# A change to a kernel

A Trainium2 kernel in raw Bass. Each change is traced through the code before it is run; then its result is given, and at the end why.

## The inputs

From the reference program:

~~~python
kernel_name = 'mk_adaln_ffn_d2_seqx_r4_59dd1c'
~~~

The reference program's inputs, by name, type and shape:

~~~text
x: float32 [8, 256, 512]
itok_Bx257_0_4111: int32 [8, 257]
itok_B_37_3939: int32 [8]
itok_B_0_6: int32 [8]
L0_cond_Wq: float32 [512, 512]
L0_cond_Wk: float32 [256, 512]
L0_cond_Wv: float32 [256, 512]
L0_cond_Wo: float32 [512, 512]
L0_cond_q_norm_scale: float32 [64]
L0_cond_k_norm_scale: float32 [64]
L0_cond_k_blocks: float32 [4112, 4, 16, 64]
L0_cond_v_blocks: float32 [4112, 4, 16, 64]
L0_ffn_gate_w: float32 [8, 512]
L0_ffn_W: float32 [512, 512]
L0_ffn_atoms: float32 [64, 4096]
L0_ffn_expert_atom_weights: float32 [8, 64]
L0_ffn_importance: float32 [8, 4096]
L0_ffn_mask_idx: int32 [4096]
L1_cond_W: float32 [512, 512]
L1_cond_A: float32 [8, 16, 512]
L1_cond_Bm: float32 [8, 512, 16]
L1_cond_scalings: float32 [8]
L1_ffn_gate_w: float32 [512, 8]
L1_ffn_fc1_w: float32 [8, 512, 512]
L1_ffn_fc1_b: float32 [8, 512]
L1_ffn_fc2_w: float32 [8, 512, 512]
L1_ffn_fc2_b: float32 [8, 512]
L1_ffn_alpha: float32 [8]
~~~

## The kernel

This version passes the check below. Parts that the changes do not touch are left out, as marked.

~~~python
import itertools
import numpy as np
import concourse.bass as bass
from concourse import mybir
from contextlib import ExitStack
F32 = mybir.dt.float32
BF16 = mybir.dt.bfloat16
I32 = mybir.dt.int32
ALU = mybir.AluOpType
ACT = mybir.ActivationFunctionType
AX = mybir.AxisListType.X
P = 128
NB, T, D = 8, 256, 512
N = NB * T
NT = N // P
KC = D // P
NH, NG, HD = 8, 4, 64
# ... lines 18 to 20 left out
WIN = 256
NJ = 2 * WIN
NC = NJ // P
KW = WIN + P
# ... lines 25 to 29 left out
NE = 8
NS = 4096
ST = NS // P
NTILE = (2 * N + NE * (P - 1)) // P
PAIRS = (NTILE + 1) // 2
FULL = 24
FP, REST = FULL // 2, NTILE - FULL
BOTH, LAST = (0, 1), tuple(range(NTILE - 2 * (PAIRS - 1)))
# ... lines 38 to 41 left out
DX = D + 4
DG = D + NE
RANK = 16
BIG = 1e30
KD = NG * HD
HEADS = (0, 2, 1, 3, 4, 6, 5, 7)
def words(region, off, dims, dt=F32, parts=P):
    n = int(np.prod(dims))
    a = region[0:parts, off:off + n]
    if dt != F32:
        a = a.bitcast(dt)
    if len(dims) == 1:
        return a
    names = "abcd"[:len(dims)]
    return a.rearrange(f"p ({' '.join(names)}) -> p {' '.join(names)}",
                       **{c: int(d) for c, d in zip(names[1:], dims[1:])})
def program(nc, d):
    ctx = ExitStack()
    with ctx:
# ... lines 61 to 67 left out
        R2 = sb("R2", [P, 16384])
        R3 = sb("R3", [P, NT * DX])
        R4 = sb("R4", [P, NT * DX])
        zero = words(R1, 0, [2048])
        wq = words(R1, 2048, [KC, D])
        tabq_a = words(R1, 4096, [NT, HD])
        tabq_b = words(R1, 5120, [NT, HD])
        rq_a = words(R1, 6144, [D])
        rq_b = words(R1, 6656, [D])
        sq_q = [words(R2, 5120 + D // 2 * s, [D // 2], BF16) for s in range(2)]
# ... lines 78 to 80 left out
        table_bc = words(R3, 0, [BLK + NB * NBLK + 24], I32)
        hits = words(R3, 2112, [NC, 3, NB * SW])
        jrow_i = words(R3, 6500, [NJ], I32)
        win = words(R3, 7012, [NB, SB])
        eqk = words(R3, 7276, [NB, 9])
        tmp9 = words(R3, 7348, [NB, 9])
        wr_blk = words(R3, 7420, [NB, SW])
# ... lines 88 to 95 stand in the diff
        tabk_b = words(R2, 6912, [NT, HD])
        imp = words(R2, 5632, [ST, NE])
        wgt = words(R2, 15872, [ST, NE + 1])
        eaw = words(R2, 8480, [P], F32, NE)
        ang = words(R2, 8960, [NT, HD // 2])
        ang2 = words(R2, 9472, [NT, HD // 2])
        xt = [words(region, base, [KC, 4 * P]) for region, base in ((R2, 10752), (R1, 8192), (R1, 10240))]
        kv_out = [words(R2, base, [D]) for base in (12800, 13312, 4096, 4608)]
        rk_a = words(R2, 13824, [KD])
        rk_b = words(R2, 14080, [KD])
        nrm = [words(R2, 14336 + KD * s, [KD]) for s in range(2)]
        sq = [words(R2, base, [KD]) for base in (14848, 15104, 5120, 5376)]
        sin_t = words(R2, 15360, [NT, HD // 2])
        cos_t = words(R2, 15872, [NT, HD // 2])
        k_t = [words(R2, 1024 * s, [2, NJ]) for s in range(2)]
        q_in = words(R2, 2048, [2, D])
        q_t = [words(R2, 3072 + 1024 * s, [4, T]) for s in range(2)]
        msk_s = [words(R2, 12800 + KW * s, [KW]) for s in range(4)]
        prob = [words(R2, 5888 + KW * s, [KW]) for s in range(4)]
        prob_t = [words(R2, base, [4, NJ // P - 1, P]) for base in (7424, 14336)]
        mask = words(R2, 8960, [2, KW])
        beyond = words(R2, 9728, [NJ])
        o_t = [words(R2, base, [KC, P]) for base in (10240, 15872)]
        stage = [words(R2, 10752 + 1024 * s, [1024]) for s in range(2)]
        w_o = words(R4, 0, [KC, DG])
        w0_t = words(R4, KC * DG, [KC, D])
        kv = [words(R4, KC * DG + 2048 + 2048 * s, [NC, D]) for s in range(2)]
        m_w = words(R1, 0, [KC, NE, D])
        a_rows = words(R3, 0, [NT, DX])
        xs_in = [words(R3, base, [DX]) for base in (0, DX, 2056, 2056 + DX)]
        xs_t = [words(R3, 1032 + 512 * s, [KC, P]) for s in range(2)]
        h_t = [words(R3, 2056 + 512 * s, [KC, P]) for s in range(2)]
        y_sb = [words(R3, 3088 + 512 * s, [D]) for s in range(2)]
        fc1_s = [words(R3, 4112 + 2048 * s, [KC, D]) for s in range(2)]
        yb = [words(R4, 512 * s, [D]) for s in range(2)]
        fc1 = words(R2, 0, [KC, NE, D])
        fc2 = words(R1, 0, [KC, NE, D])
        b2_bc = words(R4, 4096, [NE, D])
        x_row = [words(R3, 512 * s, [D]) for s in range(2)]
        y1 = [words(R3, 1024 + 512 * s, [D]) for s in range(2)]
        x1 = [words(R3, 3072 + 512 * s, [D]) for s in range(2)]
        x1_t = [words(R3, 4096 + 512 * s, [KC, P]) for s in range(2)]
        xa_t = [words(R3, 5120 + 128 * s, [P]) for s in range(2)]
        w1_t = words(R3, 5376, [KC, DG])
        lora_a = words(R3, 5376 + KC * DG, [KC, P])
        lora_b = sb("lora_b", [P, DG])
        zrow = sb("zrow", [P, DX])
        end_i = sb("end_i", [P, NE], I32)
        x2_rows = words(R4, 0, [NT, DX])
        ident = sb("ident", [P, P])
# ... lines 146 to 148 left out
        masks = sb("masks", [P, (KW + NJ) // 2])
        band = words(masks, 0, [KW // 2], BF16)
        jrow = words(masks, KW // 2, [NJ // 2], BF16)
        gate0 = sb("gate0", [P, KC, NE])
        gate1 = sb("gate1", [P, KC, NE])
        w1_g = sb("w1_g", [P, KC, NE])
# ... lines 155 to 157 left out
        lo = sb("lo", [P, NB])
# ... lines 159 to 169 left out
        gains = sb("gains", [P, 2, HD])
        inv_f = sb("inv_f", [P, HD // 2])
# ... lines 172 to 234 left out
        ex_r = edge[:].rearrange("p a b c -> p (a b c)")[:, 0:2 * PAIRS]
        row_i = sb("row_i", [P, NTILE], I32)
        tile_io = sb("tile_io", [P, REST])
        rest_c = [words(region, base, [REST, 2 * NE]) for region, base in ((R4, KC * DG + 2048), (R3, 3088))]
        rest_m = [words(region, base, [REST, 2 * NE]) for region, base in ((R4, KC * DG + 2304), (R3, 3344))]
        ps = ctx.enter_context(nc.psum_tensor("ps", [P, 8, 512], F32))
        rows_d = nc.dram_tensor("rows", [ROWS, DX], F32, kind="Internal").ap()
        def bank(b, dims=None):
# ... lines 243 to 246 left out
            a = ps[:, b, 0:n]
            if len(dims) == 1:
                return a
# ... lines 250 to 256 stand in the diff
        S2 = {}
        for name in ("mstage kvd kvc "
                     "l_tx l_xt l_mm l_ye l_st k_in k_tx k_xt k_w k_m1 k_hg k_m2 k_ye k_yb k_st "
                     "c_in c_x1 c_tx c_xt c_xa c_xe c_h c_x2 c_g c_st").split():
            S2[name] = sem2(name)
        S4 = {name: [sem(f"{name}_{i}") for i in range(4)] for name in ("x_in", "p1k", "l_in")}
# ... lines 263 to 265 left out
        USES = {"open": ("p0", "q0"),
                "first": ("q1", "p0", "ct0", "p1", "ct1", "q0", "k0", "k1"),
                "mid": ("a0", "q1", "h0", "p0", "a1", "p1", "h1", "q0", "k0", "k1", "rt"),
                "last": ("a0", "q1", "h0", "a1", "h1", "rt", "a2"),
                "after": ("h2", "rt")}
        NO, NF, NM, NL = (len(USES[k]) for k in ("open", "first", "mid", "last"))
        def uses(B):
            kind = "open" if B < 0 else "first" if B == 0 else "mid" if B < NB - 1 else "last" if B < NB else "after"
            base = 0 if B < 0 else NO if B == 0 else NO + NF + NM * (min(B, NB - 1) - 1) + (NL if B == NB else 0)
            return {x: base + n for n, x in enumerate(USES[kind])}
# ... lines 276 to 279 left out
        def zero_ends(eng, n, experts):
            eng.wait_ge(S["r_end"], n)
            for e in experts:
                end = eng.value_load(end_i[0:1, e:e + 1], min_val=0, max_val=ROWS - P * NE)
                eng.dma_start(rows_d[bass.ds(end, P), :], zrow[:]).then_inc(S["zrows"], 16)
        @block.sync
        def _(sp):
# ... lines 287 to 305 left out
            chunked = "(k p) n -> p k n"
# ... lines 307 to 309 left out
            sp.dma_start(wq, d["wqkv_t"].rearrange(chunked, p=P)[:, :, 0:D]).then_inc(S["w_q"], 16)
# ... lines 311 to 317 left out
            def zero_cells(n):
                sp.dma_start(mb[:, 2048 * n:2048 * (n + 1)], zero).then_inc(S["zdone"], 16)
            for t in range(NT):
                sp.wait_ge(S["p1o"], t + 1)
                sp.dma_start(np_v[:, t, :], kv_out[t % 4]).then_inc(S4["p1k"][t % 4], 16)
                if t == 0:
                    sp.dma_start(gate0[:], d["gate0_t"].rearrange(chunked, p=P)).then_inc(S["raw_dma"], 16)
# ... lines 325 to 338 stand in the diff
            a0, x0, a1 = (d[n].rearrange("(c p a) n -> c p (a n)", c=NB, p=P) for n in ("acc0", "x", "acc1"))
            mst = d["m_buf"][0:CELLS, :].rearrange("(k p r) e -> p k (r e)", k=KC, p=P)
            def fetch_m(m):
# ... lines 342 to 344 left out
            sp.wait_ge(S["s_dot"], 1)
            sp.wait_ge(S["pre_w"], 2)
            for k in range(KC):
                for x in range(2):
                    row = HD * (4 * (k // 2) + 2 * x + k % 2)
                    sp.dma_start(w_o[HD * x:HD * (x + 1), k, 0:D], d["wo_t"][row:row + HD, :]).then_inc(S["att_w"], 16)
            sp.dma_start(w0_t, d["w0_t"].rearrange(chunked, p=P)).then_inc(S["att_w"], 16)
            sp.wait_ge(S["s_pv"], 1)
            for n in range(2, 8):
# ... lines 354 to 359 stand in the diff
                for m in range(4 * b - 18, 4 * b - 16) if b in (5, 6) else (10, 11) if b == 7 else ():
                    sp.wait_ge(S["m_done"], m - 1)
                    fetch_m(m)
# ... lines 363 to 366 left out
                if b in (1, 2):
                    e = 4 * (b - 1)
                    sp.dma_start(xs_end[:, e:e + 4, :], zero[:, 0:DX].unsqueeze(1).broadcast_to([P, 4, DX])).then_inc(S["zdone"], 16)
                if b == 4:
                    sp.wait_ge(S["mscat"], 16 * ST)
# ... lines 372 to 402 left out
            with sp.Fori(0, FP // 2 - 1) as h:
# ... lines 404 to 406 left out
            sp.wait_ge(S["zrows"], 16 * NE)
            with sp.Fori(FP // 2 - 1, PAIRS // 2 - 2) as h:
                rows0(2 * h, 0)
                rows0(2 * h + 1, 2)
            rows0(PAIRS - 4, 0)
            rows0(PAIRS - 3, 2, LAST)
# ... lines 413 to 421 left out
            def x_io(c0, c1):
                with sp.Fori(c0, c1) as i:
# ... lines 424 to 440 left out
            with sp.Fori(0, FP - 1) as i:
                rows1(i)
            sp.wait_ge(S["q_ok"], 2)
            sp.wait_ge(S["zrows"], 32 * NE)
            with sp.Fori(FP - 1, PAIRS - 2) as i:
                rows1(i)
            rows1(PAIRS - 2, LAST)
        @block.gpsimd
        def _(po):
            po.iota(iot[:, 0:32], [[1, 32]], base=0, channel_multiplier=0)
            po.iota(iot[:, 32:33], [[0, 1]], base=0, channel_multiplier=1)
            po.iota(tile_ii, [[1, REST]], base=FULL, channel_multiplier=0)
            po.iota(jrow_i, [[1, NJ]], base=-WIN, channel_multiplier=0)
            po.memset(ident[:], 0.0)
# ... lines 455 to 457 left out
            po.affine_select(out=ident[:], in_=ident[:], compare_op=ALU.not_equal, fill=1.0, base=0,
# ... lines 459 to 467 left out
            po.affine_select(out=tri[:], in_=tri[:], compare_op=ALU.is_gt, fill=0.0, base=0,
                             pattern=[[1, P]], channel_multiplier=-1)
            po.affine_select(out=band[:], in_=band[:], compare_op=ALU.is_gt, fill=1.0, base=0,
                             pattern=[[1, KW]], channel_multiplier=-1)
            po.drain()
            po.affine_select(out=band[:], in_=band[:], compare_op=ALU.is_ge, fill=1.0, base=WIN,
                             pattern=[[-1, KW]], channel_multiplier=1)
            po.drain().then_inc(S["consts"], 1)
            chunked = "(k p) n -> p k n"
# ... lines 477 to 481 left out
            def inverse_roots(src, out, k):
                x, y, t = nw_x[:, 0:k], nw_y[:, 0:k], nw_t[:, 0:k]
                step(po.tensor_scalar(x, src, 1.0 / HD, RMS_EPS, ALU.mult, ALU.add))
# ... lines 485 to 498 left out
            def old_rows(b):
                for c in range(2):
                    col = c * NB + b
                    po.indirect_dma_start(out=kv[b % 2][:, c, :], out_offset=None, in_=d["kv_pool"],
                                          in_offset=bass.IndirectOffsetOnAxis(ap=old_idx[:, col:col + 1], axis=0)
                                          ).then_inc(S2["kvc"][b % 2], 16)
            def new_rows(b):
                po.wait_ge(S["idx_n"], 1 if b < 2 else 2 if b < 5 else 3)
                for c in (2, 3):
                    col = c * NB + b
                    po.indirect_dma_start(out=kv[b % 2][:, c, :], out_offset=None, in_=d["new_kv"],
                                          in_offset=bass.IndirectOffsetOnAxis(ap=new_idx[:, col:col + 1], axis=0)
# ... lines 511 to 515 left out
            def over_rows(b):
                po.wait_ge(S2["kvc"][b % 2], 32 * (b // 2 + 1))
                for c in range(2):
                    col = c * NB + b
                    po.indirect_dma_start(out=kv[b % 2][:, c, :], out_offset=None, in_=d["new_kv"],
                                          in_offset=bass.IndirectOffsetOnAxis(ap=new_idx[:, col:col + 1], axis=0),
# ... lines 522 to 526 left out
            def cells(t):
                if t:
                    po.wait_ge(S["mscat"], 16 * t)
                po.indirect_dma_start(out=d["m_buf"],
                                      out_offset=bass.IndirectOffsetOnAxis(ap=cell_i[:, t:t + 1], axis=0),
                                      in_=tot[:, t, :], in_offset=None, compute_op=ALU.add
                                      ).then_inc(S["mscat"], 16)
# ... lines 534 to 542 left out
            po.wait_ge(S["delta"], 1)
# ... lines 544 to 547 left out
            po.wait_ge(S["cell_ok"], 1)
            po.wait_ge(S["zdone"], 16 * 9)
# ... lines 550 to 575 left out
            po.wait_ge(S["zdone"], 16 * 11)
            for b in (NB - 2, NB - 1):
                po.wait_ge(S["r_slot"], b + 1)
                for t in (2 * b, 2 * b + 1):
                    if t == NT - 1:
                        po.wait_ge(S["e_row"], 2)
# ... lines 582 to 612 left out
        def _(pe):
            def chunks(out, lhs, rhs, first=True, last=True):
                for k in range(KC):
                    m = pe.matmul(out, lhs(k), rhs(k), start=(k == 0 and first), stop=(k == KC - 1 and last))
                return m
            def turn4(out, src):
# ... lines 619 to 625 stand in the diff
                    pe.wait_ge(S4["x_in"][t // 4], 16)
                wait(pe, S["kv_nr"], t - 7)
                chunks(ps[:, t % 8, :], lambda k: xt[t // 4 % 3][:, k, t % 4 * P:(t % 4 + 1) * P], lambda k: wkv[:, k, :]).then_inc(S["kv_mm"], 1)
            bk, bc = S["bk"], S["bc"]
            def turn_k4(out, s, p):
                for c in range(NC):
                    m = pe.transpose(out[:, c * P:(c + 1) * P], kv[s][:, c, p * P:(p + 1) * P], ident[:])
                return m
            def queries(t, b):
                pe.wait_ge(S["xq"], 16 * (t // 2) + 16)
                return chunks(ps[:, b, :], lambda k: xq[:, k, t % 2 * P:(t % 2 + 1) * P], lambda k: wq[:, k, :])
            def project_q(at, t):
                wait(pe, bc, at[f"p{t % 2}"])
                queries(t, 0).then_inc(bk, 1)
            def turn_q(at, t):
                qt = t % 2
                pe.wait_ge(S["q_rp"], t + 1)
                wait(pe, bc, at[f"q{qt}"])
                turn4(ps[:, 0, :], q_in[:, qt, :]).then_inc(bk, 1)
            def turn_k(at, p, s):
                wait(pe, bc, at[f"k{p}"])
                turn_k4(ps[:, 0, :], s, p).then_inc(bk, 1)
            def dots(B, j, s):
                wait(pe, S["s_mx"], 16 * B + 2 * j - 2)
                for u in (2 * j, 2 * j + 1):
                    qt, h = u // NH, HEADS[u % NH]
                    g = h // 2
                    base, p, jj = 64 * (g % 2), g // 2, (g // 2) * 2 + h % 2
                    pe.matmul(ps[:, 2 + u % 4, 0:KW], q_t[s][base:base + 64, jj, qt * P:(qt + 1) * P],
                              k_t[s][base:base + 64, p, qt * P:qt * P + KW], start=True, stop=True).then_inc(S["s_dot"], 1)
            def turn_p(B, u):
                wait(pe, S["s_sc"], 16 * B + u + 1)
                wait(pe, S["s_pe"], 16 * B + u - 1)
                for c in range(3):
                    m = pe.transpose(ps[:, 6 + u % 2, c * P:(c + 1) * P], prob[u % 4][:, c * P:(c + 1) * P], ident[:])
                m.then_inc(S["s_pt"], 1)
            def mix(B, m, s):
# ... lines 663 to 666 left out
                for c in range(3):
                    for x in range(2):
                        g = NG + 2 * (m % 2) + x
                        n = pe.matmul(ps[HD * x:HD * (x + 1), 1, KC // 2 * P * (m % 2):KC // 2 * P * (m % 2 + 1)].rearrange("p (i q) -> p i q", q=P),
                                      kv[s][:, qt + c, g * HD:(g + 1) * HD], prob_t[m % 2][:, x::2, c, :], start=(c == 0), stop=(c == 2))
                n.then_inc(S["s_pv"], 1)
            def half(x, b):
                lo, hi = (0, D // 2) if x[0] == "a" else (D // 2, DG)
                return chunks(ps[:, b, 0:hi - lo], lambda k: o_t[int(x[1]) % 2][:, k, :], lambda k: w_o[:, k, lo:hi])
            def project(at, x, outs):
                wait(pe, S["s_ot"], outs)
                wait(pe, bc, at[x])
                half(x, 0).then_inc(bk, 1)
            at_v = atoms.rearrange("a (p t) -> a t p", t=ST)
            def cell_deltas():
                pe.wait_ge(S["pre_c"], 1)
# ... lines 683 to 686 left out
                        m = pe.matmul(ps[64 * y:64 * y + 64, 6 + y, t * NE:(t + 1) * NE], at_v[64 * y:64 * y + 64, t, :],
                                      eaw_t[64 * y:64 * y + 64, :], start=True, stop=True)
                m.then_inc(S["delta"], 1)
            def cell_sums(at, x):
# ... lines 691 to 696 stand in the diff
            def count(at, n):
                wait(pe, S["r_sel"], n)
                wait(pe, bc, at["rt"])
                sel = selb16[:].rearrange("p t e -> p (t e)")
                pe.matmul(ps[:, 0, 0:2 * NE], tri[:], sel, start=True, stop=True)
                pe.matmul(ps[:, 0, 2 * NE:4 * NE], ones[:], sel, start=True, stop=True).then_inc(bk, 1)
            def gates0():
                pe.wait_ge(S["pre_c"], 1)
# ... lines 705 to 717 stand in the diff
                    if j == 0 and first:
                        pe.wait_ge(bc, uses(-1)["q0"] + 1)
                        pe.wait_ge(S["o_kc"], 2)
                        pe.wait_ge(S["q_rp"], 2)
                    elif j == 0:
                        pe.wait_ge(bc, uses(B - 1)["k1"] + 1)
                        if B == 1:
                            pe.wait_ge(S["att_w"], 16 * (2 * KC + 1))
                    if j == NH // 2:
                        pe.wait_ge(bc, at["q1"] + 1)
# ... lines 728 to 732 left out
                    if j == 2 and not last:
                        project_q(at, 2 * B + 2)
                    if j == 4 and not last:
                        project_q(at, 2 * B + 3)
                    if j == 4 and last:
                        project(at, "h1", 2 * B)
                    if j == 6 and not last:
                        turn_q(at, 2 * B + 2)
                    if j == 7 and not last:
                        turn_k(at, 1, 1 - s)
# ... lines 743 to 750 stand in the diff
                        if u >= 0 or not first:
                            turn_p(B if u >= 0 else B - 1, u % 16)
                    if j == 1 and not first:
# ... lines 754 to 764 left out
                    if j == 6 and not last:
# ... lines 766 to 769 left out
                    if j == 7 and last:
                        project(at, "a2", 2 * B + 1)
            opening = uses(-1)
            pe.wait_ge(S["w_q"], 16)
            pe.wait_ge(S["kv_nr"], NT - 6)
            pe.wait_ge(S["eaw_ok"], 1)
            pe.transpose(ps[:, 1, 192:192 + NE], eaw, ident[0:NE, 0:NE]).then_inc(S["pre_w"], 1)
# ... lines 777 to 783 stand in the diff
            pe.wait_ge(S2["kvd"][0], 64)
            for p in range(2):
                turn_k4(ps[:, 3 + p, :], 0, p).then_inc(S["o_k"], 1)
            periods(pe, period)
            at = uses(NB)
            for u in (14, 15):
                turn_p(NB - 1, u)
            project(at, "h2", 2 * NB - 1)
            mix(NB - 1, 3, 1)
# ... lines 793 to 799 stand in the diff
                pe.wait_ge(load, landed)
                wait(pe, done[s], i)
                turn4(ps[:, s, :], x).then_inc(turned[s], 1)
# ... lines 803 to 806 left out
            def layer0(h, odd, now, after):
                i = 2 * h + odd
                es = [pe.value_load(ex_i[0:1, bass.ds(2 * i + s, 1)], min_val=0, max_val=NE - 1) for s in now]
                for s in now:
                    pe.wait_ge(S2["l_xt"][s], i + 1)
                    wait(pe, S2["l_ye"][s], i)
                    chunks(ps[:, 2 + s, :], lambda k: xs_t[s][:, k, :], lambda k: m_w[:, k, es[s], :]
                           ).then_inc(S2["l_mm"][s], 1)
                    if s in after:
# ... lines 816 to 821 stand in the diff
            pe.wait_ge(S["q_ok"], 1)
            with pe.Fori(FP // 2, PAIRS // 2 - 1) as h:
                layer0(h, 0, BOTH, BOTH)
# ... lines 825 to 830 stand in the diff
                pe.wait_ge(S2["c_x1"][s], i + 1)
                wait(pe, S2["c_xt"][s], i)
                turn4(ps[:, s, :], x1[s]).then_inc(S2["c_tx"][s], 1)
# ... lines 834 to 839 left out
            def linear(i, first, more):
                for s in range(2):
# ... lines 842 to 845 left out
                    chunks(ps[:, 2 + s, 0:P], lambda k: lora_a[:, k, :], lambda k: x1_t[s][:, k, :]).then_inc(S2["c_xa"][s], 1)
                for s in range(2):
                    wait(pe, S2["c_x2"][s], i)
                    chunks(ps[:, 4 + s, 0:D // 2], lambda k: x1_t[s][:, k, :], lambda k: w1_t[:, k, 0:D // 2], last=False)
# ... lines 850 to 852 left out
                    pe.matmul(ps[:, 4 + s, 0:D // 2], xa_t[s], lora_b[:, 0:D // 2], start=False, stop=True).then_inc(S2["c_h"][s], 1)
                    chunks(ps[:, 6 + s, 0:DG - D // 2], lambda k: x1_t[s][:, k, :], lambda k: w1_t[:, k, D // 2:DG], last=False)
                    pe.matmul(ps[:, 6 + s, 0:DG - D // 2], xa_t[s], lora_b[:, D // 2:DG], start=False, stop=True
# ... lines 856 to 858 left out
            for s in range(2):
                turn_x1(0, s)
            linear(0, True, True)
# ... lines 862 to 871 stand in the diff
            def layer1(i, now, after):
                es = [pe.value_load(ex_i[0:1, bass.ds(2 * i + s, 1)], min_val=0, max_val=NE - 1) for s in now]
                for s in now:
# ... lines 875 to 877 left out
                    for c in range(KC):
                        m = chunks(ps[:, 2 + s, c * P:(c + 1) * P], lambda k: fc1_s[s][:, k, c * P:(c + 1) * P],
# ... lines 880 to 883 left out
                for s in now:
                    pe.wait_ge(S2["k_hg"][s], i + 1)
                    wait(pe, S2["k_yb"][s], i)
                    chunks(ps[:, 6 + s, :], lambda k: h_t[s][:, k, :], lambda k: fc2[:, k, es[s], :]
# ... lines 888 to 893 stand in the diff
            with pe.Fori(FP, PAIRS - 2) as i:
                layer1(i, BOTH, BOTH)
            layer1(PAIRS - 2, BOTH, LAST)
            layer1(PAIRS - 1, LAST, ())
        @block.scalar
        def _(ac):
            chunked = "(k p) n -> p k n"
            ac.dma_start(wkv, d["wqkv_t"].rearrange(chunked, p=P)[:, :, D:2 * D]).then_inc(S["w_kv"], 16)
# ... lines 902 to 913 left out
            def squares(t):
                ac.wait_ge(S["kv_mm"], t + 1)
                wait(ac, S["rst"], 2 * (t // 2) - 2)
                for h in range(NG):
                    c = ac.activation(sq[t % 4][:, h * HD:(h + 1) * HD], ps[:, t % 8, h * HD:(h + 1) * HD], ACT.Square, accum_out=ss[:, t % 4, h:h + 1])
                c.then_inc(S["kv_sq"], 1)
            def scaled(t):
# ... lines 921 to 925 left out
                for h in range(NG):
                    ac.activation(nrm[t % 2][:, h * HD:(h + 1) * HD], ps[:, t % 8, h * HD:(h + 1) * HD], ACT.Copy, scale=rstd[:, t % 4, h:h + 1])
                wait(ac, S4["p1k"][t % 4], 16 * (t // 4))
                ac.activation(kv_out[t % 4][:, KD:D], ps[:, t % 8, KD:D], ACT.Copy).then_inc(S["kv_nr"], 1)
            for t in range(2):
                squares(t)
            for n in range(NT // 2):
# ... lines 933 to 935 left out
                if n == NT // 2 - 1:
                    ac.wait_ge(S["pre_w"], 1)
                    ac.activation(eaw_t[:], ps[:, 1, 192:192 + NE], ACT.Copy).then_inc(S["pre_c"], 1)
                for t in (2 * n, 2 * n + 1):
                    scaled(t)
            bk, bc = S["bk"], S["bc"]
            def copy_bank(b, dst):
                return ac.activation(dst, ps[:, b, :] if len(dst.shape) == 2 else ps[:, b, :].rearrange("p (a b) -> p a b", b=P),
                                     ACT.Copy)
            def out_of(use, dst):
                wait(ac, bk, use + 1)
                copy_bank(0, dst).then_inc(bc, 1)
            def squares_of(t, b):
                wait(ac, S["q_nw"], t // 2)
                for h in range(NH):
                    c = ac.activation(sq_q[t % 2][:, h * HD:(h + 1) * HD], ps[:, b, h * HD:(h + 1) * HD], ACT.Square,
                                      accum_out=ssq[:, t % 2 * NH + h:t % 2 * NH + h + 1])
                c.then_inc(S["q_ss"], 1)
            def squares_q(at, t):
                ac.wait_ge(bk, at[f"p{t % 2}"] + 1)
                squares_of(t, 0)
            def row_low(at, x, t):
                wait(ac, bk, at[x] + 1)
                ac.activation(a_rows[:, t, 0:D // 2], ps[:, 0, 0:D // 2], ACT.Copy).then_inc(bc, 1)
# ... lines 960 to 964 left out
            def evac(B, u):
                wait(ac, S["s_pt"], 16 * B + u + 1)
                wait(ac, S["s_pv"], 4 * B + u // 4 - 1)
                ac.activation(prob_t[u // 4 % 2][:, u % 4].rearrange(flat), ps[:, 6 + u % 2, 0:KW], ACT.Copy).then_inc(S["s_pe"], 1)
# ... lines 969 to 972 left out
            def o_out(B, qt, read):
                wait(ac, bk, read)
                wait(ac, S["s_pv"], 4 * B + 2 * qt + 2)
                copy_bank(1, o_t[qt].rearrange(flat)).then_inc(S["s_ot"], 1)
            def period(B, s, mid, first, last):
                at = uses(B)
                for j in range(NH):
                    if j == 1:
                        q_out(at, 1, s)
                    if j == 2 and not first:
                        o_out(B - 1, 1, uses(B - 1)["h1"] + 1 if B > 1 else 0)
# ... lines 984 to 987 left out
                    if j == 6 and not last:
                        q_out(at, 0, 1 - s)
                    if j == 7 and not last:
                        k_out(at, 1, 1 - s)
                    for u in (2 * j, 2 * j + 1):
                        expo(B, u)
                    if j == 0 and not first:
# ... lines 995 to 1003 stand in the diff
                        squares_q(at, 2 * B + 3)
                    if j == 6 and not last:
                        k_out(at, 0, 1 - s)
# ... lines 1007 to 1009 left out
            opening = uses(-1)
# ... lines 1011 to 1019 left out
            evac(NB - 1, 15)
            o_out(NB - 1, 1, uses(NB - 1)["h1"] + 1)
            ac.wait_ge(S["e_lg"], 1)
# ... lines 1023 to 1028 stand in the diff
            fc1_v = d["fc1"].rearrange("e (k p) n -> p k e n", p=P)
            def load_fc(dst, src, m, pieces, signal):
                k, n = m // pieces, NE // pieces
                e = slice(n * (m % pieces), n * (m % pieces + 1))
                ac.dma_start(dst[:, k, e], src[:, k, e]).then_inc(signal, 16)
            def layer0(i, slots=BOTH):
                for s in slots:
                    ac.wait_ge(S2["l_tx"][s], i + 1)
                    wait(ac, S2["l_mm"][s], i)
# ... lines 1038 to 1054 stand in the diff
                ac.wait_ge(S2["l_st"][s], 16 * ((NTILE + 1 - s) // 2))
            fc2_v = d["fc2"].rearrange("e (k p) n -> p k e n", p=P)
            def turned(i, s):
                ac.wait_ge(S2["c_tx"][s], i + 1)
                wait(ac, S2["c_h"][s], i)
                ac.activation(x1_t[s].rearrange(flat), ps[:, s, :], ACT.Copy).then_inc(S2["c_xt"][s], 1)
            def x2_out(i, s):
                ac.wait_ge(S2["c_h"][s], i + 1)
                ac.activation(x2_rows[:, 2 * i + s, 0:D // 2], ps[:, 4 + s, 0:D // 2], ACT.Copy)
                ac.wait_ge(S2["c_g"][s], i + 1)
                ac.activation(x2_rows[:, 2 * i + s, D // 2:D], ps[:, 6 + s, 0:D // 2], ACT.Copy)
                if s == 0:
                    ac.wait_ge(S["r_sel"], NB + i)
                ac.activation(lg[:, s, :], ps[:, 6 + s, D // 2:DG - D // 2], ACT.Copy).then_inc(S2["c_x2"][s], 1)
# ... lines 1069 to 1081 left out
            for i in range(KC):
                outs(i)
                load_fc(fc2, fc2_v, 2 * i, 2, S["fc2_d"])
                load_fc(fc2, fc2_v, 2 * i + 1, 2, S["fc2_d"])
            with ac.Fori(KC, NT // 2 - 1) as i:
# ... lines 1087 to 1091 left out
            ac.wait_ge(S["b1_p"], 1)
            ac.activation(b1_t.rearrange(flat), ps[:, 4, 0:NE * KC], ACT.Copy)
            ac.drain()
            ac.wait_ge(S["r_ok"], 2)
            ac.wait_ge(S["fc1_d"], 64 * KC)
            def weights(i, s):
                e = ac.value_load(ex_i[0:1, bass.ds(2 * i + s, 1)], min_val=0, max_val=NE - 1)
                wait(ac, S2["k_m1"][s], i)
                ac.activation(fc1_s[s], fc1[:, :, e, :], ACT.Copy).then_inc(S2["k_w"][s], 1)
# ... lines 1101 to 1114 left out
            with ac.Fori(0, FP - 1) as i:
                gelu(i, BOTH, BOTH)
            ac.wait_ge(S["q_ok"], 2)
            with ac.Fori(FP - 1, PAIRS - 2) as i:
                gelu(i, BOTH, BOTH)
            gelu(PAIRS - 2, BOTH, LAST)
            gelu(PAIRS - 1, LAST, ())
        @block.vector
        def _(ve):
            TT, TS, CP = ve.tensor_tensor, ve.tensor_scalar, ve.tensor_copy
# ... lines 1125 to 1136 left out
            TT(ang, pos[:].unsqueeze(2).broadcast_to([P, NT, HD // 2]), inv_f[:].unsqueeze(1).broadcast_to([P, NT, HD // 2]), ALU.mult)
# ... lines 1138 to 1170 left out
            CP(lo[:], ints[:, 8:16])
# ... lines 1172 to 1178 left out
            hh = HD // 2
# ... lines 1180 to 1182 left out
            def tables(w, a, b):
                for h in range(2):
                    TT(a[:, :, h * hh:(h + 1) * hh], cos_t, gains[:, w, h * hh:(h + 1) * hh].unsqueeze(1).broadcast_to([P, NT, hh]), ALU.mult)
                TT(b[:, :, 0:hh], sin_t, gains[:, w, hh:HD].unsqueeze(1).broadcast_to([P, NT, hh]), ALU.mult)
                TT(b[:, :, hh:HD], sin_t, gains[:, w, 0:hh].unsqueeze(1).broadcast_to([P, NT, hh]), ALU.mult)
# ... lines 1188 to 1198 left out
            def index_work():
# ... lines 1200 to 1213 left out
                TS(off[:], lo[:], part[:, 2:3], None, ALU.add)
# ... lines 1215 to 1218 left out
                TT(eqk, iof[:, 0:9].unsqueeze(1).broadcast_to([P, NB, 9]), carry[:].unsqueeze(2).broadcast_to([P, NB, 9]), ALU.is_equal)
# ... lines 1220 to 1226 left out
                TT(wr_tok, iof[:, 0:SW].unsqueeze(1).broadcast_to([P, NB, SW]), first[:].unsqueeze(2).broadcast_to([P, NB, SW]), ALU.add)
# ... lines 1228 to 1235 left out
                TS(wr_tok, iof[:, 0:SW].unsqueeze(1).broadcast_to([P, NB, SW]), float(BLK), float(BLK), ALU.mult, ALU.add)
                ve.drain()
                TT(wr_tok, wr_tok, lo[:].unsqueeze(2).broadcast_to([P, NB, SW]), ALU.subtract)
                TS(ntf[0][:], iof[:, 0:NB], float(T), None, ALU.mult)
                ve.drain()
                TT(wr_tok, wr_tok, ntf[0][:].unsqueeze(2).broadcast_to([P, NB, SW]), ALU.add)
                TT(edge[:, 0], off[:].unsqueeze(2).broadcast_to([P, NB, NB]), lo[:].unsqueeze(1).broadcast_to([P, NB, NB]), ALU.is_ge)
# ... lines 1243 to 1247 left out
                TT(fidx[:, 0:2], fidx[:, 0:2], off[:].unsqueeze(1).broadcast_to([P, 2, NB]), ALU.add)
# ... lines 1249 to 1252 left out
                for b0, b1 in ((0, 2), (2, 5), (5, 8)):
                    nb, bs = b1 - b0, slice(b0, b1)
                    hv = hits[:, :, 0:nb, :]
                    for c in range(NC):
                        TT(hv[:, c], blk[:, c, bs].unsqueeze(2).broadcast_to([P, nb, NB * SW]),
                           wr_blk.rearrange("p b s -> p (b s)").unsqueeze(1).broadcast_to([P, nb, NB * SW]), ALU.is_equal)
                    ve.drain()
                    yield
                    for c in range(NC):
                        TT(hv[:, c], hv[:, c], wr_tok.rearrange("p b s -> p (b s)").unsqueeze(1).broadcast_to([P, nb, NB * SW]), ALU.mult)
# ... lines 1263 to 1276 left out
                    TT(bv, bv, off[:, bs].unsqueeze(1).broadcast_to([P, NC, nb]), ALU.add)
# ... lines 1278 to 1287 left out
            def rope(src, ra, rb_, a, b, heads, t):
                sv = src.rearrange("p (h x d) -> p h x d", x=2, d=hh)
                bv = rb_.rearrange("p (h x d) -> p h x d", x=2, d=hh)
                TT(ra.rearrange("p (h d) -> p h d", d=HD), src.rearrange("p (h d) -> p h d", d=HD),
                   a[:, t, :].unsqueeze(1).broadcast_to([P, heads, HD]), ALU.mult)
                for y in range(2):
                    last = TT(bv[:, :, y], sv[:, :, 1 - y], b[:, t, y * hh:(y + 1) * hh].unsqueeze(1).broadcast_to([P, heads, hh]), ALU.mult)
                return last
# ... lines 1296 to 1303 left out
            def rope_q(t):
                ve.wait_ge(S["q_ss"], t + 1)
                last = rope(ps[:, 2 if t == 1 else 0, :], rq_a, rq_b, tabq_a, tabq_b, NH, t)
                if t != 1:
                    last.then_inc(S["bc"], 1)
                ve.drain()
                if t > 1:
                    ve.wait_ge(S["bk"], uses(t // 2 - 1 - (1 - t % 2))[f"q{t % 2}"] + 1)
                TT(q_in[:, t % 2, :], rq_a, rq_b, ALU.add).then_inc(S["q_rp"], 1)
                ve.drain()
            def sparse_eq(first, last):
                if first == 0:
                    ve.wait_ge(S["mask_d"], 16)
                for c in range(first, last):
                    t = slice(4 * c, 4 * c + 4)
                    TT(eq_all[:, t], mask_bc.rearrange("p (s t) -> p t s", t=ST)[:, t], ms_f[:, t].unsqueeze(2).broadcast_to([P, 4, P]),
                       ALU.is_equal).then_inc(S["eqa"], 1)
            index = index_work()
            next(index)
            def key_roots(n):
# ... lines 1324 to 1331 left out
                step(TS(x, ss[:, r].rearrange(flat), 1.0 / HD, RMS_EPS, ALU.mult, ALU.add))
# ... lines 1333 to 1339 left out
            for n in range(NT // 2):
                if n == NT // 2 - 2:
                    key_roots(NT // 2 - 1)
                for x in range(2):
                    rope_k(2 * n + x)
                if n in (0, 1, 2, 3, 4):
# ... lines 1346 to 1354 stand in the diff
                TS(mark_w[:, 1:2], mark_w[:, 0:1], 1.8, None, ALU.mult)
                ve.wait_ge(S["delta"], 1)
                for x in range(2):
                    half = slice(64 * x, 64 * x + 64)
                    TT(wgt[half, :, 0:NE], ps[half, 6 + x, 0:ST * NE].rearrange("p (t e) -> p t e", e=NE), imp[half], ALU.mult)
                ve.drain().then_inc(S["wgt_ok"], 1)
            def take_cells(x):
                ve.wait_ge(S["bk"], uses(0)[f"ct{x}"] + 1)
# ... lines 1363 to 1365 left out
                TS(dup[:, half], sums_v[:, :, NE], mark_w[:, 1:2], None, ALU.is_ge).then_inc(S["bc"], 1)
            def move_cells():
# ... lines 1368 to 1378 left out
                ve.drain().then_inc(S["cell_ok"], 1)
            bk, bc = S["bk"], S["bc"]
# ... lines 1381 to 1385 left out
            def build_mask(qt):
                ve.scalar_tensor_tensor(mask[:, qt, :], beyond[:, qt * P:qt * P + KW], -BIG, band[:], ALU.mult, ALU.min)
                ve.drain()
            def tops(B, j):
# ... lines 1390 to 1392 left out
                wait(ve, S["s_dot"], 16 * B + 2 * j + 2)
# ... lines 1394 to 1397 left out
                for u in (2 * j, 2 * j + 1):
                    ve.tensor_tensor_reduce(out=msk_s[u % 4], in0=ps[:, 2 + u % 4, 0:KW], in1=mask[:, u // NH, :],
# ... lines 1400 to 1408 left out
            def row_high(at, x, t, half):
                wait(ve, bk, at[x] + 1)
                CP(a_rows[:, t, D // 2:D], ps[:, 0, 0:D // 2])
                TS(lg[:, half, :], ps[:, 0, D // 2:DG - D // 2], 50.0, -50.0, ALU.min, ALU.max).then_inc(bc, 1)
            def add_cells():
                for m in range(16):
                    k, r = KC - 1 - m // 4, P * (m % 4)
                    for q in range(2):
# ... lines 1417 to 1422 left out
                        add = TT(m_w[:, k, e, r:r + P], stage[m % 2].rearrange("p (r e) -> p e r", e=NE)[:, e],
                                 w0_t[:, k, r:r + P].unsqueeze(1).broadcast_to([P, 4, P]), ALU.add)
# ... lines 1425 to 1427 left out
            def b3(a):
                return a.unsqueeze(2).broadcast_to([P, 2, NE])
            def rb(a):
                return a.unsqueeze(1).broadcast_to([P, 2, NE])
            def choose(layer):
# ... lines 1433 to 1457 left out
                if layer == 1:
                    TT(t3.rearrange("p c t e -> p (c t) e"), chosen_e[:].rearrange("p c t e -> p (c t) e"),
                       alpha_bc[:].unsqueeze(1).broadcast_to([P, 4, NE]), ALU.mult)
# ... lines 1461 to 1463 left out
            def place(rows, t, layer, pre, tot_b, done):
# ... lines 1465 to 1478 left out
                TT(t3, chosen_e[:], t1[:].unsqueeze(1).broadcast_to([P, 2, 2, NE]), ALU.mult)
# ... lines 1480 to 1492 left out
            def place0(at, t):
                wait(ve, bk, at["rt"] + 1)
                ve.memset(junk[:, 3:4], 0.0)
                return place(a_rows, t, 0, ps[:, 0, 0:2 * NE], ps[:, 0, 2 * NE:4 * NE], (bc, 1))
            def ends():
                ve.drain()
                CP(end_i[:], run[:])
                ve.drain().then_inc(S["r_end"], 1)
# ... lines 1501 to 1560 left out
            def period(B, s, mid, first, last):
                at = uses(B)
                for j in range(NH):
# ... lines 1564 to 1601 left out
                    if j == 7 and last:
                        wait(ve, bk, at["a2"] + 1)
                        CP(a_rows[:, 2 * B, 0:D // 2], ps[:, 0, 0:D // 2]).then_inc(bc, 1)
# ... lines 1605 to 1638 left out
            ve.wait_ge(S["e_in"], 1)
            TS(lg[:, 1, :], ps[:, 2, D // 2:DG - D // 2], 50.0, -50.0, ALU.min, ALU.max).then_inc(S["e_lg"], 1)
# ... lines 1641 to 1827 left out
~~~

## The check

Each version is built for the chip and then run in the instruction-level simulator with its race detector on. The run must end, and the outputs must be finite and agree with the reference within bounds. A version can fail by a data race, a semaphore race, a deadlock, NaN or inf, wrong values, a read of memory that it has not written, or a refusal by the build. The simulator fills memory that was never written with NaN and refuses most reads of bytes that still belong to an earlier tile.

## Change 1, to the kernel above

~~~diff
--- before.py
+++ after.py
@@ -88,8 +88,8 @@
         wr_tok = words(R3, 7556, [NB, SW])
         tile_ii = words(R3, 7700, [REST], I32)
         raw_wo = words(R4, 0, [KC, D])
-        raw_w1 = words(R4, 2048, [KC, D])
-        raw_b = words(R3, 7740, [KC, P])
+        raw_w1 = [words(R2, base, [KC // 2, D]) for base in (0, 3072)]
+        raw_b = words(R2, 2048, [KC, P])
         atoms = words(R4, KC * DG + 4096, [NS // 2])
         wkv = words(R2, 0, [KC, D])
         tabk_a = words(R2, 5888, [NT, HD])
@@ -250,7 +250,7 @@
             return a.rearrange("p (a b) -> p a b", b=int(dims[-1]))
         S = {}
         for name in ("rope_d gain_d p0_dma table_d imp_d mask_d atoms_d w_kv w_q raw_dma consts zero_ok rope_in rope_r idx_ok idx_n eaw_in imp_s eaw_ok mark_in mark_ok "
-                     "delta wgt_ok eqa cell_ok pre_w pre_c b1_p zdone r_end zrows mscat bk bc e_in e_lg e_row "
+                     "delta wgt_ok eqa cell_ok pre_w pre_c raw1 gates_w b1_p zdone r_end zrows mscat bk bc e_in e_lg e_row "
                      "s_dot s_mx s_exp s_sc s_pt s_pe s_pv s_ot m_done att_w kv_mm kv_sq kv_nr rst rst_l step p1r p1o o_p1 o_k o_kc q_ss q_nw q_rp xq "
                      "r_sel r_slot r_ok q_ok l_f l_ex l_mt k_mt r_l r_lexp acc_z xs_sc x2_sc w5 w1_ok b1_d b2_d fc1_d fc2_d c_rt c_rtc").split():
             S[name] = sem(name)
@@ -325,14 +325,10 @@
                     sp.dma_start(gate1[:], d["gate1"].rearrange(chunked, p=P)).then_inc(S["raw_dma"], 16)
                 if t == 1:
                     sp.dma_start(raw_wo, d["wo"].rearrange(chunked, p=P)).then_inc(S["raw_dma"], 16)
-                if t == 2:
-                    sp.dma_start(raw_w1, d["w1"].rearrange(chunked, p=P)).then_inc(S["raw_dma"], 16)
-                if t == 3:
-                    sp.dma_start(raw_b, d["b_o"].rearrange(chunked, p=P)).then_inc(S["raw_dma"], 16)
                 if t in (4, 5):
                     x = t - 4
                     sp.dma_start(atoms[64 * x:64 * x + 64, :], d["atoms"][:, NS // 2 * x:NS // 2 * (x + 1)]).then_inc(S["atoms_d"], 16)
-                if t == 6:
+                if t == 2:
                     sp.dma_start(mask_bc, d["mask_idx"].partition_broadcast(P)).then_inc(S["mask_d"], 16)
                 if t in (8, 10):
                     zero_cells(t // 2 - 4)
@@ -354,6 +350,12 @@
                 zero_cells(n)
             sp.dma_start(d["m_buf"][CELLS:CELLS + P, :], zero[:, 0:NE]).then_inc(S["zdone"], 16)
             for b in range(NB):
+                if b == NB - 1:
+                    sp.wait_ge(S["s_dot"], 16 * b)
+                    sp.wait_ge(S["bc"], uses(b - 1)["k1"] + 1)
+                    for x in range(2):
+                        sp.dma_start(raw_w1[x], d["w1"].rearrange(chunked, p=P)[:, KC // 2 * x:KC // 2 * (x + 1)]).then_inc(S["raw1"], 16)
+                    sp.dma_start(raw_b, d["b_o"].rearrange(chunked, p=P)).then_inc(S["raw1"], 16)
                 if b + 2 < NB:
                     sp.wait_ge(S["bk"], uses(b)["p1"] + 1)
                     load_q(b + 2)
@@ -619,7 +621,13 @@
                 for k in range(KC):
                     m = pe.transpose(out[:, k * P:(k + 1) * P], src[:, k * P:(k + 1) * P], ident[:])
                 return m
+            def idle(n, b, lo=0):
+                blocks = 4 - lo // P
+                for _ in range(n):
+                    pe.matmul(ps[:, b, lo:].rearrange("p (a b) -> p a b", b=P), ident[:],
+                              ident[:].unsqueeze(1).broadcast_to([P, blocks, P]), start=True, stop=True)
             pe.wait_ge(S["consts"], 1)
+            idle(6, 7)
             pe.wait_ge(S["w_kv"], 16)
             for t in range(NT):
                 if t % 4 == 0:
@@ -691,6 +699,8 @@
                 pe.wait_ge(S["eqa"], ST // 4)
                 pe.wait_ge(bc, at[f"ct{x}"])
                 for t in range(ST // 2):
+                    if t % 4 == 2:
+                        idle(1, 0, 2 * P)
                     m = pe.matmul(ps[:, 0, t * (NE + 1):(t + 1) * (NE + 1)], eq_all[:, ST // 2 * x + t, :], wgt[:, ST // 2 * x + t, :],
                                   start=True, stop=True)
                 m.then_inc(bk, 1)
@@ -705,13 +715,17 @@
                 for k in range(KC):
                     for x in range(2):
                         col = HD * (4 * (k // 2) + 2 * x + k % 2)
-                        chunks(ps[HD * x:HD * (x + 1), 1, k * NE:(k + 1) * NE], lambda o: raw_wo[:, o, col:col + HD],
-                               lambda o: gate0[:, o, :])
-            def gates1():
-                for k in range(KC):
-                    chunks(ps[:, 1, 64 + k * NE:64 + (k + 1) * NE], lambda o: raw_w1[:, o, k * P:(k + 1) * P],
-                           lambda o: gate1[:, o, :])
-                chunks(ps[:, 1, 128:128 + NE], lambda o: raw_b[:, o, :], lambda o: gate1[:, o, :]).then_inc(S["pre_w"], 1)
+                        m = chunks(ps[HD * x:HD * (x + 1), 1, k * NE:(k + 1) * NE], lambda o: raw_wo[:, o, col:col + HD],
+                                   lambda o: gate0[:, o, :])
+                m.then_inc(S["pre_w"], 1)
+            def gate_w1(k):
+                if k == 0:
+                    pe.wait_ge(S["raw1"], 16 * 3)
+                chunks(ps[:, 6, KW + k * NE:KW + (k + 1) * NE], lambda o: raw_w1[o // 2][:, o % 2, k * P:(k + 1) * P],
+                       lambda o: gate1[:, o, :])
+            def gate_b():
+                chunks(ps[:, 6, KW + KC * NE:KW + (KC + 1) * NE], lambda o: raw_b[:, o, :], lambda o: gate1[:, o, :]
+                       ).then_inc(S["gates_w"], 1)
             def period(B, s, mid, first, last):
                 at = uses(B)
                 for j in range(NH):
@@ -743,8 +757,8 @@
                     if j == 7 and last:
                         count(at, B)
                     if j == 1 and first:
-                        gates1()
                         pe.wait_ge(S["wgt_ok"], 1)
+                        idle(1, 7)
                     if j == 3 and first:
                         pe.wait_ge(S["pre_c"], 2)
                     for u in (2 * j - 2, 2 * j - 1):
@@ -777,7 +791,7 @@
             project_q(opening, 0)
             pe.wait_ge(S["kv_nr"], NT - 5)
             queries(1, 2).then_inc(S["o_p1"], 1)
-            pe.wait_ge(S["raw_dma"], 16 * 5)
+            pe.wait_ge(S["raw_dma"], 16 * 3)
             gates0()
             cell_deltas()
             turn_q(opening, 0)
@@ -793,7 +807,12 @@
             pe.wait_ge(S["s_ot"], 2 * NB)
             half("h1", 2).then_inc(S["e_in"], 1)
             half("a1", 3).then_inc(S["e_in"], 1)
+            gate_w1(0)
             count(at, NB)
+            for k in range(1, KC):
+                gate_w1(k)
+            gate_b()
+            idle(5, 7)
             pe.wait_ge(S["r_ok"], 1)
             pe.wait_ge(S["m_done"], 16)
             def turn_x(x, load, landed, done, turned, i, s):
@@ -816,6 +835,7 @@
                         turn_x0(i + 1, h + odd, 2 - 2 * odd, s)
             for s in range(2):
                 turn_x0(0, 0, 0, s)
+            idle(1, 7)
             with pe.Fori(0, FP // 2) as h:
                 layer0(h, 0, BOTH, BOTH)
                 layer0(h, 1, BOTH, BOTH)
@@ -825,6 +845,7 @@
                 layer0(h, 1, BOTH, BOTH)
             layer0(PAIRS // 2 - 1, 0, BOTH, LAST)
             layer0(PAIRS // 2 - 1, 1, LAST, ())
+            idle(9, 7)
             pe.wait_ge(S["w5"], 48)
             pe.wait_ge(S["w1_ok"], 1)
             def turn_x1(i, s):
@@ -862,10 +883,12 @@
             with pe.Fori(1, NT // 2 - 1) as i:
                 linear(i, False, True)
             linear(NT // 2 - 1, False, False)
+            idle(3, 1)
             count1(NT // 2, False)
             pe.wait_ge(S["b1_d"], 16)
             pe.wait_ge(S2["c_x2"][0], NT // 2)
             pe.transpose(ps[:, 4, 0:NE * KC], b1_rows, ident[0:NE * KC, 0:NE * KC]).then_inc(S["b1_p"], 1)
+            idle(14, 1)
             pe.wait_ge(S["r_ok"], 2)
             pe.wait_ge(S["fc1_d"], 64 * KC)
             pe.wait_ge(S["fc2_d"], 32 * KC)
@@ -888,6 +911,7 @@
                            ).then_inc(S2["k_m2"][s], 1)
             for s in range(2):
                 turn_x2(0, s)
+                idle(1, 5)
             with pe.Fori(0, FP) as i:
                 layer1(i, BOTH, BOTH)
             pe.wait_ge(S["q_ok"], 2)
@@ -995,9 +1019,8 @@
                         row_low(at, "a0", 2 * B - 2)
                     if j == 1 and first:
                         ac.wait_ge(S["pre_w"], 2)
-                        ac.activation(w_o[:, :, D:DG], ps[:, 1, 0:KC * NE].rearrange("p (a b) -> p a b", b=NE), ACT.Copy)
-                        ac.activation(w1_g[:].rearrange("p a b -> p (a b)"), ps[:, 1, 64:64 + KC * NE], ACT.Copy)
-                        ac.activation(lora_b[:, D:DG], ps[:, 1, 128:128 + NE], ACT.Copy).then_inc(S["pre_c"], 1)
+                        ac.activation(w_o[:, :, D:DG], ps[:, 1, 0:KC * NE].rearrange("p (a b) -> p a b", b=NE), ACT.Copy
+                                      ).then_inc(S["pre_c"], 1)
                     if j == 2 and not last:
                         squares_q(at, 2 * B + 2)
                     if j == 4 and not last:
@@ -1023,6 +1046,9 @@
             ac.activation(a_rows[:, NT - 1, D // 2:D], ps[:, 2, 0:D // 2], ACT.Copy).then_inc(S["e_row"], 1)
             ac.wait_ge(S["e_in"], 2)
             ac.activation(a_rows[:, NT - 1, 0:D // 2], ps[:, 3, 0:D // 2], ACT.Copy).then_inc(S["e_row"], 1)
+            ac.wait_ge(S["gates_w"], 1)
+            ac.activation(w1_g[:].rearrange("p a b -> p (a b)"), ps[:, 6, KW:KW + KC * NE], ACT.Copy)
+            ac.activation(lora_b[:, D:DG], ps[:, 6, KW + KC * NE:KW + (KC + 1) * NE], ACT.Copy)
             ac.wait_ge(S["xs_sc"], 32 * NT)
             ac.wait_ge(S["m_done"], 16)
             ac.wait_ge(S["r_ok"], 1)
@@ -1038,17 +1064,19 @@
                     ac.activation(xs_t[s].rearrange(flat), ps[:, s, :], ACT.Copy).then_inc(S2["l_xt"][s], 1)
                 ac.wait_ge(S["l_f"], i + 1)
                 ac.activation(ew[:], ew_in[:], ACT.Exp).then_inc(S["l_ex"], 1)
-            for i in range(4 * KC):
+            for i in range(4 * KC + 2):
                 layer0(i)
-                load_fc(fc1, fc1_v, i, 4, S["fc1_d"])
+                if i < 4 * KC:
+                    load_fc(fc1, fc1_v, i, 4, S["fc1_d"])
                 if i == 1:
                     zero_ends(ac, 1, range(NE // 2, NE))
-                if i == 3 * KC:
+                if i == 4 * KC:
                     ac.activation(w1_t[:, :, D:DG], w1_g[:], ACT.Copy).then_inc(S["w1_ok"], 1)
                     ac.dma_start(w1_t[:, :, 0:D], d["w1_t"].rearrange(chunked, p=P)).then_inc(S["w5"], 16)
+                if i == 4 * KC + 1:
                     ac.dma_start(lora_a, d["a_t"].rearrange(chunked, p=P)).then_inc(S["w5"], 16)
                     ac.dma_start(lora_b[:, 0:D], d["b_t"]).then_inc(S["w5"], 16)
-            with ac.Fori(4 * KC, PAIRS - 1) as i:
+            with ac.Fori(4 * KC + 2, PAIRS - 1) as i:
                 layer0(i)
             layer0(PAIRS - 1, LAST)
             for s in range(2):
@@ -1346,9 +1374,13 @@
                     next(index)
                 if n in (2, 4):
                     next(index)
+                if n == 3:
+                    sparse_eq(0, 2)
+                if n == 4:
+                    sparse_eq(2, 3)
                 if n == 5:
                     tables(0, tabq_a, tabq_b)
-            sparse_eq(0, 4)
+            sparse_eq(3, 4)
             def cell_weights():
                 ve.wait_ge(S["mark_ok"], 1)
                 CP(wgt[:, :, NE], mark_w[:, 0:1].broadcast_to([P, ST]))
~~~

### Trace

1. Hunks in order.
- `raw_w1` becomes two R2 pieces (0..1024, 3072..4096); `raw_b` moves to R2 2048..2560.
- Semaphores `raw1` and `gates_w` are new.
- SP drops the w1 and b_o loads at t 2 and 3, and the mask load goes from t=6 to t=2.
- SP at b=7 waits `s_dot` 112 and `bc`, then issues three DMAs on `raw1`.
- PE gets `idle`, first used on bank 7 before the key projections.
- `cell_sums` gets idles in bank 0, columns 256..512.
- `gates0` now increments `pre_w`; `gates1` becomes `gate_w1`/`gate_b` in bank 6, columns 384..424.
- `gates1` leaves the first period and an idle on bank 7 comes in; the `raw_dma` target is 48.
- The tail gets the gates and `idle(5,7)`; further idles use banks 7, 7, 1, 1, 5.
- ACT copies only w_o's gates early, and w1_g and lora_b after `gates_w`.
- ACT unrolls 18 layer-0 trips; the w1 loads move to i=16 and 17.
- VectorE runs `sparse_eq` earlier, in pieces.

2. New R2 places. Sizes: each raw_w1 half is 2*512 = 1024 words, raw_b is 4*128 = 512. `k_t[0]` is 0..1024, `q_in` 2048..3072, `q_t[0]` 3072..4096. The tail's `mix(NB - 1, 3, 1)` gives s=1 for period 7, so period 7 reads k_t[1] and q_t[1]. Does anyone still use slot 0? Period 6 dots read k_t[0] and q_t[0]; `wait_ge(S["s_dot"], 16 * b)` is 112, every dot of periods 0..6. Writes of slot 0 for period 6 precede those dots through `bc`. In period 6, `q_out(at, 0, 1 - s)` and `k_out(at, 1, 1 - s)` write slot 1; period 7 guards the next ones with `not last`. Closed.

3. Is q_in still live? Period 7 has a "q1" use, so token tile 15 is turned there from `q_in[:, 1]`, words 2560..3072. raw_b ends at 2560. Tile 14 sits in q_in[:, 0] and is turned as "q0" of period 6. In "mid" the order is q0, k0, k1, so `bc` at `uses(6)["k1"] + 1` comes after the q0 copy. There is no tile 16 to write q_in[:, 0] again. The extents just touch and do not overlap.

4. Next owner of those words: fc1 covers all of R2. ACT issues `load_fc(fc1...)` only after `ac.wait_ge(S["gates_w"], 1)`, which is on the last gate_b matmul. The Trainium skill's TensorE page says matmuls complete in program order, so all raw_w1 and raw_b reads are over.

5. DMA counts. `raw1` gets 3*16 = 48, all awaited by `pe.wait_ge(S["raw1"], 16 * 3)` before any read. `raw_dma` now gets gate0, gate1 and raw_wo: 48, matching `16 * 3`. gate1, read much later, is covered by that same PE wait. raw_wo is last read in gates0; its last matmul takes `pre_w` to 2 (the eaw transpose gave 1), and SP waits 2 before writing w_o over it. w0_t no longer has raw_w1 under it.

6. Bank 1 early. ACT waits `pre_w` 2, copies columns 0..32, increments `pre_c` to 2. PE waits `pre_c` 2 at j=3 of the first period, before mixes write bank 1. The removed gates1 writes leave no reader of columns 64..136.

7. Bank 6 late. turn_p(7,14) and its evacuation used bank 6. PE passes `wait_ge(S["s_ot"], 2 * NB)` = 16 before gate_w1(0); ACT increments s_ot in o_out(7,1) after evac 15. So neither bank 6 nor bank 7 has an active reader. KW = 384, gates end at 424 < 512. Each gate group finishes before the next start=True, which clears bits and not data (the Trainium skill's PSUM page), so finished columns survive. ACT reads after gates_w; printed later writers of bank 6 are in `linear` and `layer1`, behind `w1_ok`, which ACT increments after those copies. Clean.

8. Can the new waits form a cycle? ACT raises `e_row` twice and then waits gates_w; PE reaches gate_b after count(at,8), which needs VectorE's choice from lg and the ordinary bc chain. The `e_row` incs are already out. No printed VectorE step there needs a later ACT action. SP at b=7 delays fetch_m(10) and (11). Those already need `m_done` 9 and 10. Whether VectorE wants stage 10 inside period 6 depends on left-out lines; the fetch pace, four per b with 2,3 at b=5, points to period 7.

9. `idle`: output [P,4,128] on 512 columns, moving operand ident broadcast to 512 columns, one bank, fp32, legal. With lo=256 there are 2 blocks, 256 columns. ident is ready by `consts`. First idle: bank 7 before t=7, same engine. In cell_sums the sums occupy 16*9 = 144 columns, clear of 256, and bank 0 is owned by PE until the bk increment. Cleared bits do not hurt single start/stop matmuls.

10. idle(1,7) at j=1 follows `wgt_ok`, so VectorE has finished with banks 6 and 7; turn_p(0,1) writes bank 7 later. Around layer 0, the banks printed are 0..3, so bank 7 is idle. idle(3,1) follows the last linear, whose x1_t operands need ACT's copy from bank 1; count1's bank is left out, but turn_x1 already fills all of bank 1. idle(1,5): ACT's last low-half read of bank 5 precedes its lg copy, c_x2[1], and so the routing behind `r_ok` 2. Closed in that form.

11. ACT loop: 4*KC+2 = 18, NTILE = 5112//128 = 39, PAIRS = 20, so Fori(18,19) has one trip and i=19 follows. load_fc still runs 16 times, w5 still reaches 48, w1_ok comes at i=16. ACT's read of w1_g stands behind its waits on `l_mm`, which PE raises after waiting for `l_xt`, an ACT increment later than the w1_g copy, and lora_b's gate columns precede w1_ok, which PE waits for.

12. sparse_eq: pieces 0..2, 2..3, 3..4 give the same four increments. mask_d is issued at t=2, behind p1o 3, so VectorE at n=3 cannot be blocked by itself. The places of mask_bc and eq_all are left out, as is where ms_f is formed; nothing printed shows an overlap.

13. Weighing: no printed line yields a fault. The riskiest new access is the load over q_in and slot 0 during period 7, closed by `s_dot` 112 and bc past k1 of period 6. Residual doubt lies in the hidden places of mask_bc and eq_all and in fetch pacing. The forecast is a pass.

Verdict before the run: it passes the check (chance of passing: 80 in 100).

### Result

The version passed the check.

## Why change 1 passed

A near version failed with a data race:

~~~text
PsumBankConflict: PSUM bank conflict (core 0): Activation READ(ps) and the earlier PE WRITE(ps) both use PSUM bank 6, partitions 0-31, and nothing orders them: the earlier instruction is PE instruction #1147 and engine Activation is only synchronized with PE instructions through #1138.
Prior Instruction I-3909 :  PE Matmult out=[dt.float32@ps_set+3456:[[4096, 128], [1, 8]]] in=[dt.float32@gate1_set+24:[[32, 128], [1, 8]], dt.float32@R2_set+3584:[[16384, 128], [1, 128]]] start_tensor_calc=False stop_tensor_calc=True tile_size=(128, 128) tile_position=(0, 0) 
[cut]
~~~

From that version to this one (the hunks that bear on the fault; 5 others are left out):

~~~diff
--- before.py
+++ after.py
@@ -753,11 +755,9 @@
                     if j == 7 and not last:
                         turn_k(at, 1, 1 - s)
-                    if j in (3, 6) and last:
-                        gate_w1(j // 3 - 1)
                     if j == 7 and last:
-                        gate_w1(2)
                         count(at, B)
                     if j == 1 and first:
                         pe.wait_ge(S["wgt_ok"], 1)
+                        idle(1, 7)
                     if j == 3 and first:
                         pe.wait_ge(S["pre_c"], 2)
@@ -801,5 +801,4 @@
             periods(pe, period)
             at = uses(NB)
-            gate_w1(3)
             for u in (14, 15):
                 turn_p(NB - 1, u)
@@ -809,7 +808,10 @@
             half("h1", 2).then_inc(S["e_in"], 1)
             half("a1", 3).then_inc(S["e_in"], 1)
+            gate_w1(0)
+            count(at, NB)
+            for k in range(1, KC):
+                gate_w1(k)
             gate_b()
-            count(at, NB)
-            idle(15, 7)
+            idle(5, 7)
             pe.wait_ge(S["r_ok"], 1)
             pe.wait_ge(S["m_done"], 16)
~~~

The easiest place to break was bank 6. `gate_w1` and `gate_b` write columns 384 to 423, while `evac` reads `ps[:, 6 + u % 2, 0:KW]`, columns 0 to 383, of the same bank. Disjoint columns do not help. The Trainium skill's PSUM page and the message both set the rule: two engines on one bank and quadrant must be ordered.

The near version called `gate_w1(j // 3 - 1)` at j=3 and j=6 of the last period. Its message names an output at 3456 = 6*512 + 384, with inputs `gate1`+24 (o=3) and `R2`+3584 = 3072 + 512. That is the last matmul of `gate_w1(0)`. The reader is likely `evac(7, 2)`. Its `s_pt` wait covers PE's work only up to its own transposes. If #1138 is the last of these, three transposes of u=3, two dots and four gate matmuls reach #1147.

Here all the gate calls stand after `pe.wait_ge(S["s_ot"], 2 * NB)`. ACT makes the sixteenth `s_ot` increment in `o_out(NB - 1, 1, ...)`, after `evac(NB - 1, 15)`, so every bank 6 evacuation is over. ACT returns to bank 6 only after `ac.wait_ge(S["gates_w"], 1)`, which `gate_b` raises last.

On a chip. No chip run of this version is shown, and a pass in the simulator leaves that open.

The trace in hindsight. The forecast was right. Step 7 decided it: it took `s_ot` at 16 as the end of bank 6 evacuation and `gates_w` as the guard of the later ACT read. Step 13 ranked the R2 load above this bank, though the near run failed at the bank. 

Step 8 rested on left-out lines for the `m_done` pace. Step 12 rested on left-out lines for `mask_bc`, `eq_all` and `ms_f`. Step 10 leaned on the unprinted bank of `count1` and the unprinted middle of `layer1`. The pass settles these doubts for the simulated run: no deadlock, and no overlap or bank conflict was reported.

To carry over. When PE work moves into spare columns of a PSUM bank that another engine evacuates, check that PE waits for that engine's last read of the whole bank before the first new matmul, and that the next read waits for the last one. Disjoint columns do not order the two engines.
